# A change to a kernel

A Trainium2 kernel in raw Bass. Each change is traced through the code before it is run; then its result is given, and at the end why.

## The inputs

From the reference program:

~~~python
kernel_name = 'mk_xattn_ffn_d1_seqx_r4_3669d0'
~~~

The reference program's inputs, by name, type and shape:

~~~text
x: float32 [2, 512, 1024]
ctx_4096: float32 [2, 1024, 1024]
L0_xattn_x1_scale: float32 [1]
L0_xattn_x1_zp: float32 [1]
L0_xattn_x2_scale: float32 [1]
L0_xattn_x2_zp: float32 [1]
L0_ffn_W_base: float32 [1024, 1024]
L0_ffn_b_base: float32 [1024]
L0_ffn_W_router: float32 [8, 1024]
L0_ffn_A_stack: float32 [8, 16, 1024]
L0_ffn_B_stack: float32 [8, 1024, 16]
~~~

## The kernel

This version passes the check below. Parts that the changes do not touch are left out, as marked.

~~~python
from contextlib import ExitStack
import concourse.bass as bass
from concourse import mybir
P = 128
ALU = mybir.AluOpType
ACT = mybir.ActivationFunctionType
AX = mybir.AxisListType
F32 = mybir.dt.float32
F32R = mybir.dt.float32r
F16 = mybir.dt.float16
BF16 = mybir.dt.bfloat16
U8 = mybir.dt.uint8
I32 = mybir.dt.int32
U32 = mybir.dt.uint32
OFFSET = 1024.0
OFFSET_PAIR = 0x64006400
MIDDLE = 128.0
EPS = 1e-5
Y_SCALE = 1024.0
W_TOP = 16384.0
FLOOR = 1e-30
EXPONENT = 0x7F800000
RSQRT_SEED = float(0x5F3759DF)
SCALING = 2.0
POWER_SUM = float(268 << 23)
def xattn_ffn(nc, x, ctx_kv, quant, w_t, bias, ar_t, b_t, out):
    B, S, D = x.shape
    T = B * S // P
    K = D // P
    ER = b_t.shape[0]
    EX = 8
    RANK = ER // EX
    AR = ar_t.shape[1] // K
    H = 512
    NH = D // H
    N = B * K
    WARM_UP = 24
    KEEP_WARM = (2, 5, 3)
    RING = 8
    TB = T // B
# ... lines 41 to 45 left out
    with ExitStack() as stack:
        def sb(name, shape, dt):
            return stack.enter_context(nc.sbuf_tensor(name, shape, dt))
        def sem(name):
            return stack.enter_context(nc.semaphore(name))
# ... lines 51 to 60 left out
        ar_raw = sb("ar_raw", [P, K, AR], F32)
# ... lines 62 to 69 left out
        yt_lo = sb("yt_lo", [P, 2, K, P], F16)
# ... lines 71 to 76 left out
        ones16 = sb("ones16", [P, 3 * P], F16)
        ones_b = sb("ones_b", [P, P], BF16)
        diag = sb("diag", [P, 3, P], BF16)
        expert_i = sb("expert_i", [P, EX], I32)
        expert = sb("expert", [P, EX], F32)
# ... lines 82 to 95 left out
        power = sb("power", [P, 3], F32)
        power_w, power_ar = power[:, 0:1], power[:, 1:3]
        scale_ar = sb("scale_ar", [P, 2], F32)
        scale_w = sb("scale_w", [P, 1], F32)
# ... lines 100 to 111 left out
        c2 = sb("c2", [P, EX], F32)
        cw = sb("cw", [P, EX], F32)
        ps = stack.enter_context(nc.psum_tensor("ps", [P, 8, H], F32))
        (s12, d1, z2c, col_scale, col_bias, row_scale, row_shift, centre_1, minus_centre, den_scale,
         w_undo, ratio) = (con[:, i:i + 1] for i in range(12))
        def s1_bank(t):
            return 2 * (t % 2) if t < TB else 6
        def a1_bank(t):
            return 4 + t % 2
        def low_bytes(tile):
            return tile.bitcast(U8)[:, 0:2 * D:2]
        def ar_bank(t):
            return 3 if t == 1 else 2
        COLSUM_BANK = 6
        WARM_BANK = 5
        PEAK_W_BANK = 4
        PEAK_AR_BANK = 2
        YT_BANKS = slice(6, 8)
        OUT_BANK = [4, 0]
        LAST_PIECES = ((0, H), (H, H + H // 2), (H + H // 2, D))
        PEAKS_W = K - 1
        quant_in = sem("quant_in")
        x0_half = sem("x0_half")
        x_in = [sem(f"x_in{t}") for t in range(T)]
        stage_in = [sem(f"stage_in{r}") for r in range(RING)]
        ar_in, b_in, bias_in = sem("ar_in"), sem("b_in"), sem("bias_in")
        stored = sem("stored")
        ident_ready, iota_ready, ident16_ready, ones_ready = (sem(n) for n in ("ident_ready", "iota_ready",
                                                                              "ident16_ready", "ones_ready"))
        a1_filled, a1_rest_filled, a2_first_filled, a2_filled = sem("a1_filled"), sem("a1_rest_filled"), sem("a2_first_filled"), sem("a2_filled")
        consts_ready = sem("consts_ready")
        vec_step = sem("vec_step")
        x_scaled, x_measured, x_quantised = (sem(n) for n in ("x_scaled", "x_measured", "x_quantised"))
        a1_transposed, a1t_ready = sem("a1_transposed"), sem("a1t_ready")
        ctx_ready = sem("ctx_ready")
        stage1_done, x1_summed = sem("stage1_done"), sem("x1_summed")
        colsum_done, corr_ready = sem("colsum_done"), sem("corr_ready")
        x1_ready = sem("x1_ready")
        rows_summed = sem("rows_summed")
        floor_set = sem("floor_set")
        w_peaks, w_diag_ready, w_peaks_spread, w_scale_ready = (sem(n) for n in ("w_peaks", "w_diag_ready",
                                                                              "w_peaks_spread", "w_scale_ready"))
        ar_peaks, ar_diag_ready, ar_peaks_spread, ar_scale_ready = (
            sem(n) for n in ("ar_peaks", "ar_diag_ready", "ar_peaks_spread", "ar_scale_ready"))
        ar_hi_ready, ar_lo_ready = sem("ar_hi_ready"), sem("ar_lo_ready")
        w_hi_ready, w_lo_ready = sem("w_hi_ready"), sem("w_lo_ready")
        b_hi_ready, b_lo_ready = sem("b_hi_ready"), sem("b_lo_ready")
        y_measured, pool_step = sem("y_measured"), sem("pool_step")
        y_scaled, y_ready, y_transposed = sem("y_scaled"), sem("y_ready"), sem("y_transposed")
        first_half_hi, first_half_lo = sem("first_half_hi"), sem("first_half_lo")
        yt_hi_ready, yt_lo_ready = sem("yt_hi_ready"), sem("yt_lo_ready")
        y_hi_ready, y_lo_ready = sem("y_hi_ready"), sem("y_lo_ready")
        yt_hi_in, yt_lo_in = [sem(f"yt_hi_in{i}") for i in range(2)], [sem(f"yt_lo_in{i}") for i in range(2)]
        a1t_in = sem("a1t_in")
        ar_done = sem("ar_done")
        gate_diff, gate_exp, hc_ready = sem("gate_diff"), sem("gate_exp"), sem("hc_ready")
        hc_transposed, hct_hi_ready, hct_lo_ready = sem("hc_transposed"), sem("hct_hi_ready"), sem("hct_lo_ready")
        out_done, bias_added, out_summed = sem("out_done"), sem("bias_added"), sem("out_summed")
        def ctx_staged(n):
            return stage_in[n % RING], 16 if n < K else 48
        def w_staged(k):
            return stage_in[k], 32
        def yt_hi_landed(t):
            return yt_hi_in[t % 2], 16 * (t // 2)
        def yt_lo_landed(t):
            return yt_lo_in[t % 2], 16 * (t // 2)
        block = stack.enter_context(nc.Block())
        @block.sync
        def _(sp):
            def load_x(t):
                sp.dma_start(xs[:, t, :], x_tiles[t]).then_inc(x_in[t], 16)
            def load_ctx(n):
                if n >= K:
                    sp.wait_ge(w_lo_ready, n - K + 1)
                sp.dma_start(stage[:, n % RING, :], ctx_tiles[n]).then_inc(stage_in[n % RING], 16)
            def load_w(k):
                sp.wait_ge(ctx_ready, k + 1)
                sp.dma_start(stage[:, k, :], w_tiles[k]).then_inc(stage_in[k], 16)
            sp.dma_start(xs[:, 0, 0:H], x_tiles[0][:, 0:H]).then_inc(x0_half, 16)
            sp.dma_start(xs[:, 0, H:D], x_tiles[0][:, H:D]).then_inc(x_in[0], 16)
            for n in range(3):
                load_ctx(n)
            load_x(1)
            load_ctx(3)
            load_ctx(4)
            load_x(2)
            load_ctx(5)
            load_ctx(6)
            load_x(3)
            load_ctx(7)
            for k in range(K):
                load_w(k)
            sp.dma_start(ar_raw[:, :, :].rearrange("p k c -> p (k c)"), ar_t).then_inc(ar_in, 16)
            load_x(4)
            sp.dma_start(b_raw[:, :], b_t).then_inc(b_in, 16)
            sp.dma_start(bias_sb[:, :], bias.partition_broadcast(P)).then_inc(bias_in, 16)
            load_x(5)
            load_x(6)
            load_x(7)
            def yt_free(t):
                if t == 2:
                    sp.wait_ge(ar_done, 2)
                else:
                    sp.wait_ge(out_done, t - 1)
            def transpose_y_hi(t):
                yt_free(t)
                sp.wait_ge(y_hi_ready, t - 1)
                sp.dma_start_transpose(yt_hi[:, t % 2, :, :], y_hi[:, :]).then_inc(yt_hi_in[t % 2], 16)
            def transpose_y_lo(t):
                yt_free(t)
                sp.wait_ge(y_lo_ready, t - 1)
                sp.dma_start_transpose(yt_lo[:, t % 2, :, :], y_lo[:, :]).then_inc(yt_lo_in[t % 2], 16)
            def transpose_a1(t):
                sp.wait_ge(x_quantised, t + 1)
                sp.wait_ge(stage1_done, t - 3)
                sp.dma_start_transpose(a1_t[:, t % 4, :, :], a1[:, t, :]).then_inc(a1t_in, 16)
            def store(t):
                sp.wait_ge(out_summed, t + 1)
                sp.dma_start(out_tiles[t], xs[:, t, :]).then_inc(stored, 16)
            for n in range(K, N):
                load_ctx(n)
# ... lines 233 to 243 left out
            for i, (start, end) in enumerate(LAST_PIECES):
                sp.wait_ge(out_summed, T + i)
                sp.dma_start(out_tiles[T - 1][:, start:end], xs[:, T - 1, start:end]).then_inc(stored, 16)
            sp.wait_ge(stored, 16 * (T - 1 + len(LAST_PIECES)))
        @block.gpsimd
        def _(pool):
            def fill(tile):
                return nc.gpsimd.memset(tile.rearrange("p t d -> p (t d)").bitcast(U32), OFFSET_PAIR)
            steps = [0]
            def then(ins):
                steps[0] += 1
                ins.then_inc(pool_step, 1)
                pool.wait_ge(pool_step, steps[0])
            def inverse_root(mv, t):
                w = slice(t, t + 1)
                whole, guess, part = root[:, 0, w], root[:, 1, w], root[:, 2, w]
                then(nc.gpsimd.tensor_scalar(whole, mv[:, w, 1], EPS, None, ALU.add))
                then(nc.gpsimd.tensor_tensor(guess, whole, minus_half[:, w], ALU.pow))
                then(nc.gpsimd.tensor_scalar(part, whole, guess, guess, ALU.mult, ALU.mult))
                then(nc.gpsimd.tensor_scalar(part, part, -0.5, 1.5, ALU.mult, ALU.add))
                return guess, part
            def inverse_roots(mv, w):
                whole, guess, part = root[:, 0, w], root[:, 1, w], root[:, 2, w]
                then(nc.gpsimd.tensor_scalar(whole, mv[:, w, 1], EPS, None, ALU.add))
                then(nc.gpsimd.tensor_tensor(guess, whole, minus_half[:, w], ALU.pow))
                then(nc.gpsimd.tensor_tensor(part, whole, guess, ALU.mult))
                then(nc.gpsimd.tensor_tensor(part, part, guess, ALU.mult))
                then(nc.gpsimd.tensor_scalar(part, part, -0.5, 1.5, ALU.mult, ALU.add))
                then(nc.gpsimd.tensor_tensor(guess, guess, part, ALU.mult))
                return guess
            def scale_x(first, last):
                w = slice(first, last)
                pool.wait_ge(x_measured, last)
                inverse = inverse_roots(mvx, w)
                then(nc.gpsimd.tensor_scalar(q_scale[:, w], inverse, inv_s[:, 0:1], None, ALU.mult))
                then(nc.gpsimd.tensor_tensor(root[:, 2, w], mvx[:, w, 0], q_scale[:, w], ALU.mult))
                nc.gpsimd.tensor_scalar(q_bias[:, w], root[:, 2, w], -1.0, prm[:, 1:2], ALU.mult,
                                        ALU.add).then_inc(x_scaled, last - first)
            def scale_y(t):
                w = slice(t, t + 1)
                pool.wait_ge(y_measured, t + 1)
                guess, part = inverse_root(mvy, t)
                then(nc.gpsimd.tensor_scalar(y_scale[:, w], guess, part, Y_SCALE, ALU.mult, ALU.mult))
                nc.gpsimd.tensor_scalar(y_bias[:, w], mvy[:, w, 0], y_scale[:, w], -1.0, ALU.mult,
                                        ALU.mult).then_inc(y_scaled, 1)
            def make_y(t):
                pool.wait_ge(y_scaled, t + 1)
                pool.wait_ge(y_transposed, t)
                nc.gpsimd.tensor_scalar(y[:, :], xs[:, t, :], y_scale[:, t:t + 1], y_bias[:, t:t + 1], ALU.mult,
                                        ALU.add).then_inc(y_ready, 1)
# ... lines 294 to 316 left out
        def _(act):
            def quantise_ctx(n):
                if n < 4:
                    act.wait_ge(a2_first_filled, n // 2 + 1)
                elif n == 4:
                    act.wait_ge(a2_filled, 1)
                elif n == K:
                    act.wait_ge(colsum_done, 1)
                    act.wait_ge(stage1_done, TB)
                act.wait_ge(*ctx_staged(n))
                nc.scalar.activation(low_bytes(a2[:, n % K, :]), stage[:, n % RING, :], ACT.Identity,
                                     bias=prm[:, 3:4], scale=inv_s[:, 2:3]).then_inc(ctx_ready, 1)
            def make_corr(b):
                act.wait_ge(colsum_done, b + 1)
                nc.scalar.activation(corr[:, b, :].rearrange("p (h n) -> p h n", h=NH),
                                     ps[:, COLSUM_BANK:COLSUM_BANK + NH, :], ACT.Identity,
                                     bias=col_bias, scale=col_scale).then_inc(corr_ready, 1)
            def sum_row(t):
                act.wait_ge(x_quantised, t + 1)
                act.wait_ge(w_peaks, PEAKS_W)
                act.wait_ge(ar_peaks, 2)
                if t >= 2:
                    act.wait_ge(rows_summed, t - 1)
                nc.scalar.activation(junk[:, t % 2, :], a1[:, t, :], ACT.Copy, bias=-OFFSET - MIDDLE,
                                     accum_out=rowsum[:, t:t + 1]).then_inc(rows_summed, 1)
            def peaks_ar():
                act.wait_ge(ar_in, 16)
                act.wait_ge(w_peaks, PEAKS_W)
                nc.scalar.activation(junk[:, 0, :].rearrange("p (k c) -> p k c", k=K), ar_raw[:, :, 0:ER], ACT.Abs,
                                     accum_out=peak_ar[:, 0:1]).then_inc(ar_peaks, 1)
                nc.scalar.activation(junk[:, 1, 0:K * EX].rearrange("p (k c) -> p k c", k=K), ar_raw[:, :, ER:AR],
                                     ACT.Abs, accum_out=peak_ar[:, 1:2]).then_inc(ar_peaks, 1)
            def peak_of_first_w():
                act.wait_ge(*w_staged(0))
                act.wait_ge(*w_staged(1))
                nc.scalar.activation(junk[:, :, :], stage[:, 0:2, :], ACT.Abs,
                                     accum_out=peak_w[:, 0:1]).then_inc(w_peaks, 1)
            def peak_of_w(k):
                act.wait_ge(*w_staged(k))
                act.wait_ge(w_peaks, max(k - 2, 1))
                nc.scalar.activation(junk[:, k % 2, :], stage[:, k, :], ACT.Abs,
                                     accum_out=peak_w[:, k - 1:k]).then_inc(w_peaks, 1)
            def split_ar():
                act.wait_ge(ar_scale_ready, 1)
                for cols, i in ((slice(0, ER), 0), (slice(ER, AR), 1)):
                    nc.scalar.activation(ar_hi[:, :, cols], ar_raw[:, :, cols], ACT.Identity,
                                         scale=scale_ar[:, i:i + 1]).then_inc(ar_hi_ready, 1)
            def split_w(k):
                act.wait_ge(w_scale_ready, 1)
                nc.scalar.activation(w_hi[:, k, :], stage[:, k, :], ACT.Identity,
                                     scale=scale_w[:, 0:1]).then_inc(w_hi_ready, 1)
            def split_b():
                act.wait_ge(b_in, 16)
                nc.scalar.activation(b_hi[:, :], b_raw[:, :], ACT.Copy).then_inc(b_hi_ready, 1)
            def make_y_hi(t):
                act.wait_ge(y_scaled, t + 1)
                if t > 2:
                    act.wait_ge(*yt_hi_landed(t - 1))
                nc.scalar.activation(y_hi[:, :], xs[:, t, :], ACT.Identity, bias=y_bias[:, t:t + 1],
                                     scale=y_scale[:, t:t + 1]).then_inc(y_hi_ready, 1)
            def make_y(t):
                if t == 2:
                    act.wait_ge(y_transposed, 2)
                else:
                    act.wait_ge(y_lo_ready, t - 2)
                nc.scalar.activation(y[:, :], xs[:, t, :], ACT.Identity, bias=y_bias[:, t:t + 1],
                                     scale=y_scale[:, t:t + 1]).then_inc(y_ready, 1)
            def split_first_yt():
                act.wait_ge(y_transposed, 1)
                for h, ready in ((0, first_half_hi), (1, yt_hi_ready)):
                    nc.scalar.activation(yt_hi[:, 0, h * K // 2:(h + 1) * K // 2, :].rearrange("p k c -> p (k c)"),
                                         ps[:, YT_BANKS.start + h, :], ACT.Copy).then_inc(ready, 1)
            def split_yt(t):
                act.wait_ge(y_transposed, t + 1)
                nc.scalar.activation(yt_hi[:, t % 2, :, :].rearrange("p (h k) c -> p h (k c)", h=2),
                                     ps[:, YT_BANKS, :], ACT.Copy).then_inc(yt_hi_ready, 1)
            def gate_weight(t):
                act.wait_ge(gate_diff, t + 1)
                nc.scalar.activation(gate[:, 1:2], gate[:, 0:1], ACT.Exp, scale=ar_undo[:, 0:1]).then_inc(gate_exp, 1)
            def split_hct(t):
                act.wait_ge(hc_transposed, t + 1)
                nc.scalar.activation(hct_hi[:, :], ps[:, ar_bank(t), 0:P], ACT.Copy).then_inc(hct_hi_ready, 1)
            act.dma_start(prm[:, :], quant.partition_broadcast(P)).then_inc(quant_in, 16)
            act.wait_ge(ones_ready, 1)
            nc.scalar.activation(gate[:, 0:1], ones16[:, 0:1], ACT.Copy)
            act.wait_ge(quant_in, 16)
            act.wait_ge(consts_ready, 1)
            for n in range(K):
                quantise_ctx(n)
            act.wait_ge(consts_ready, 2)
            make_corr(0)
            peak_of_first_w()
            for k in range(2, K):
                peak_of_w(k)
            split_first_yt()
            for k in range(K):
                split_w(k)
            split_yt(1)
            peaks_ar()
            quantise_ctx(K)
            split_ar()
            split_b()
            for n in range(K + 1, K + 5):
                quantise_ctx(n)
            quantise_ctx(K + 5)
            gate_weight(0)
            sum_row(0)
            for n in range(K + 6, N):
                quantise_ctx(n)
            make_y_hi(2)
            split_hct(0)
            make_y(2)
            gate_weight(1)
            sum_row(1)
            split_hct(1)
            make_corr(1)
            for t in range(2, T):
                gate_weight(t)
                if t + 1 < T:
                    make_y_hi(t + 1)
                    make_y(t + 1)
                sum_row(t)
                split_hct(t)
        @block.vector
        def _(dve):
            steps = [0]
            def then(ins):
                steps[0] += 1
                ins.then_inc(vec_step, 1)
                dve.wait_ge(vec_step, steps[0])
            def add_corr(t):
                dve.wait_ge(x1_summed, t + 1)
                dve.wait_ge(corr_ready, t // TB + 1)
                nc.vector.tensor_tensor(xs[:, t, :], xs[:, t, :], corr[:, t // TB, :], ALU.add).then_inc(x1_ready, 1)
                dve.wait_ge(x1_ready, t + 1)
            def first_half_y(t):
                nc.vector.bn_stats(bny[:, t, 0, :], xs[:, t, 0:H])
            def second_half_y(t):
                then(nc.vector.bn_stats(bny[:, t, 1, :], xs[:, t, H:D]))
                nc.vector.bn_aggr(mvy[:, t, :], bny[:, t, :, :].rearrange("p a b -> p (a b)")).then_inc(y_measured, 1)
            def make_first_y():
                dve.wait_ge(y_scaled, 1)
                nc.vector.tensor_scalar(y[:, :], xs[:, 0, :], y_scale[:, 0:1], y_bias[:, 0:1], ALU.mult,
                                        ALU.add).then_inc(y_ready, 1)
            def statistics_y(t):
                first_half_y(t)
                second_half_y(t)
            def statistics_x(t):
                dve.wait_ge(x0_half if t == 0 else x_in[t], 16)
                nc.vector.bn_stats(bnx[:, t, 0, :], xs[:, t, 0:H])
                dve.wait_ge(x_in[t], 16)
                then(nc.vector.bn_stats(bnx[:, t, 1, :], xs[:, t, H:D]))
                nc.vector.bn_aggr(mvx[:, t, :], bnx[:, t, :, :].rearrange("p a b -> p (a b)")).then_inc(x_measured, 1)
# ... lines 470 to 488 left out
            def quantise_x(t):
                if t == 4:
                    dve.wait_ge(a1_rest_filled, 1)
                dve.wait_ge(x_scaled, t + 1)
                nc.vector.tensor_scalar(low_bytes(a1[:, t, :]), xs[:, t, :], q_scale[:, t:t + 1],
                                        q_bias[:, t:t + 1], ALU.mult, ALU.add).then_inc(x_quantised, 1)
            def take_a1t(t):
                dve.wait_ge(a1_transposed, t + 1)
                nc.vector.tensor_scalar(a1_t[:, t % 4, :, :].rearrange("p k c -> p (k c)"),
                                        ps[:, a1_bank(t), :].bitcast(F16), minus_centre, None,
                                        ALU.add).then_inc(a1t_ready, 1)
            def centre_a1t(t):
                tile = a1_t[:, t % 4, :, :].rearrange("p k c -> p (k c)")
                dve.wait_ge(a1t_in, 16 * (t - 3))
                nc.vector.tensor_scalar(tile, tile, minus_centre, None, ALU.add).then_inc(a1t_ready, 1)
            def sum_x1(t):
                dve.wait_ge(stage1_done, t + 1)
                dve.wait_ge(x_quantised, t + 1)
                nc.vector.scalar_tensor_tensor(
                    out=xs[:, t, :].rearrange("p (h n) -> p h n", h=NH),
                    in0=ps[:, s1_bank(t):s1_bank(t) + 2, :], scalar=s12,
                    in1=xs[:, t, :].rearrange("p (h n) -> p h n", h=NH),
                    op0=ALU.mult, op1=ALU.add).then_inc(x1_summed, 1)
            def spread_w_peaks():
                dve.wait_ge(w_peaks, PEAKS_W)
                then(nc.vector.tensor_reduce(top_w[:, :], peak_w[:, :], AX.X, ALU.max))
                nc.vector.tensor_scalar(diag[:, 0, :], ident16[:, :], top_w[:, :], None,
                                        ALU.mult).then_inc(w_diag_ready, 1)
            def make_w_scale():
                dve.wait_ge(w_peaks_spread, 1)
                then(nc.vector.tensor_reduce(power_w, ps[:, PEAK_W_BANK, 0:P], AX.X, ALU.max))
                then(nc.vector.tensor_scalar(power_w[:, :].bitcast(I32), power_w[:, :].bitcast(I32), EXPONENT, None,
                                             ALU.bitwise_and))
                nc.vector.tensor_scalar(scale_w[:, :].bitcast(I32), power_w[:, :].bitcast(I32), -1.0, POWER_SUM,
                                        ALU.mult, ALU.add).then_inc(w_scale_ready, 1)
            def spread_ar_peaks():
                dve.wait_ge(ar_peaks, 2)
                for i in range(2):
                    nc.vector.tensor_scalar(diag[:, 1 + i, :], ident16[:, :], peak_ar[:, i:i + 1], None,
                                            ALU.mult).then_inc(ar_diag_ready, 1)
            def make_ar_scale():
                dve.wait_ge(ar_peaks_spread, 1)
                then(nc.vector.tensor_reduce(power_ar,
                                             ps[:, PEAK_AR_BANK, 0:2 * P].rearrange("p (g n) -> p g n", g=2),
                                             AX.X, ALU.max))
                then(nc.vector.tensor_scalar(power_ar[:, :], power_ar[:, :], FLOOR, None, ALU.max))
                then(nc.vector.tensor_scalar(power_ar[:, :].bitcast(I32), power_ar[:, :].bitcast(I32), EXPONENT, None,
                                             ALU.bitwise_and))
                nc.vector.tensor_scalar(scale_ar[:, :].bitcast(I32), power_ar[:, :].bitcast(I32), -1.0, POWER_SUM,
                                        ALU.mult, ALU.add).then_inc(ar_scale_ready, 1)
            def make_undo():
                dve.wait_ge(ar_scale_ready, 1)
                nc.vector.tensor_scalar(ar_undo[:, :], power_ar[:, 1:2], 1.0 / (W_TOP * Y_SCALE), None, ALU.mult)
                nc.vector.tensor_scalar(w_undo, power_w[:, :], 1.0 / (W_TOP * Y_SCALE), None, ALU.mult)
                then(nc.vector.tensor_scalar(ratio, scale_ar[:, 0:1], 1.0 / (W_TOP * SCALING), None, ALU.mult))
                then(nc.vector.tensor_scalar(den_scale, power_w[:, :], ratio, None, ALU.mult))
            def split_ar():
                dve.wait_ge(ar_hi_ready, 2)
                for cols, i in ((slice(0, ER), 0), (slice(ER, AR), 1)):
                    nc.vector.scalar_tensor_tensor(out=ar_lo[:, :, cols], in0=ar_raw[:, :, cols],
                                                   scalar=scale_ar[:, i:i + 1], in1=ar_hi[:, :, cols],
                                                   op0=ALU.mult, op1=ALU.subtract).then_inc(ar_lo_ready, 1)
            def split_w(k):
                dve.wait_ge(w_hi_ready, k + 1)
                nc.vector.scalar_tensor_tensor(out=w_lo[:, k, :], in0=stage[:, k, :], scalar=scale_w[:, 0:1],
                                               in1=w_hi[:, k, :], op0=ALU.mult,
                                               op1=ALU.subtract).then_inc(w_lo_ready, 1)
            def split_b():
                dve.wait_ge(b_hi_ready, 1)
                nc.vector.tensor_tensor(b_lo[:, :], b_raw[:, :], b_hi[:, :].bitcast(F32),
                                        ALU.subtract).then_inc(b_lo_ready, 1)
            def split_first_yt():
                for h, hi_ready, lo_ready in ((0, first_half_hi, first_half_lo), (1, yt_hi_ready, yt_lo_ready)):
                    part = (slice(None), 0, slice(h * K // 2, (h + 1) * K // 2))
                    dve.wait_ge(hi_ready, 1)
                    nc.vector.tensor_tensor(yt_lo[part].rearrange("p k c -> p (k c)"), ps[:, YT_BANKS.start + h, :],
                                            yt_hi[part].rearrange("p k c -> p (k c)"),
                                            ALU.subtract).then_inc(lo_ready, 1)
            def split_yt(t):
                def halves(a):
                    return a.rearrange("p (h k) c -> p h (k c)", h=2)
                dve.wait_ge(yt_hi_ready, t + 1)
                nc.vector.tensor_tensor(halves(yt_lo[:, t % 2, :, :]), ps[:, YT_BANKS, :],
                                        halves(yt_hi[:, t % 2, :, :]), ALU.subtract).then_inc(yt_lo_ready, 1)
            def make_y_lo(t):
                dve.wait_ge(y_hi_ready, t - 1)
                dve.wait_ge(y_ready, t + 1)
                if t > 2:
                    dve.wait_ge(*yt_lo_landed(t - 1))
                nc.vector.tensor_tensor(y_lo[:, :], y[:, :], y_hi[:, :], ALU.subtract).then_inc(y_lo_ready, 1)
            def gate_tile(t):
                logits = ps[:, ar_bank(t), ER:AR]
                dve.wait_ge(ar_done, t + 1)
                then(nc.vector.max(top[:, :], logits))
                nc.vector.tensor_scalar(gate[:, 0:1], top[:, 1:2], top[:, 0:1], None,
                                        ALU.subtract).then_inc(gate_diff, 1)
                then(nc.vector.max_index(top_i[:, :], top[:, :], logits))
                then(nc.vector.tensor_copy(top_f[:, :], top_i[:, :]))
                dve.wait_ge(gate_exp, t + 1)
                then(nc.vector.tensor_scalar(gate[:, 2:3], gate[:, 1:2], 1.0, den_scale, ALU.add, ALU.mult))
                then(nc.vector.reciprocal(gate[:, 3:4], gate[:, 2:3]))
                nc.vector.tensor_scalar(c1[:, :], expert[:, :], top_f[:, 0:1], gate[:, 3:4], ALU.is_equal, ALU.mult)
                then(nc.vector.tensor_scalar(gate[:, 4:5], gate[:, 1:2], gate[:, 3:4], None, ALU.mult))
                then(nc.vector.tensor_scalar(c2[:, :], expert[:, :], top_f[:, 1:2], gate[:, 4:5],
                                             ALU.is_equal, ALU.mult))
                then(nc.vector.tensor_tensor(cw[:, :], c1[:, :], c2[:, :], ALU.add))
                if t > 0:
                    dve.wait_ge(hc_transposed, t)
                nc.vector.tensor_tensor(hc[:, :].rearrange("p (e r) -> p e r", e=EX),
                                        ps[:, ar_bank(t), 0:ER].rearrange("p (e r) -> p e r", e=EX),
                                        cw[:, :].unsqueeze(2).to_broadcast([P, EX, RANK]),
                                        ALU.mult).then_inc(hc_ready, 1)
            def split_hct(t):
                dve.wait_ge(hct_hi_ready, t + 1)
                nc.vector.tensor_tensor(hct_lo[:, :], ps[:, ar_bank(t), 0:P], hct_hi[:, :].bitcast(F32),
                                        ALU.subtract).then_inc(hct_lo_ready, 1)
            def add_bias(t):
                dve.wait_ge(rows_summed, t + 1)
                then(nc.vector.tensor_scalar(row_term[:, t:t + 1], rowsum[:, t:t + 1], row_shift, row_scale,
                                             ALU.add, ALU.mult))
                dve.wait_ge(y_ready, t + 1)
                dve.wait_ge(bias_in, 16)
                nc.vector.scalar_tensor_tensor(out=xs[:, t, :], in0=xs[:, t, :], scalar=row_term[:, t:t + 1],
                                               in1=bias_sb[:, :], op0=ALU.add, op1=ALU.add).then_inc(bias_added, 1)
            def sum_out(t):
                dve.wait_ge(out_done, t + 1)
                dve.wait_ge(bias_added, t + 1)
                nc.vector.scalar_tensor_tensor(
                    out=xs[:, t, :].rearrange("p (h n) -> p h n", n=H),
                    in0=ps[:, OUT_BANK[t % 2]:OUT_BANK[t % 2] + NH, :], scalar=w_undo,
                    in1=xs[:, t, :].rearrange("p (h n) -> p h n", n=H),
                    op0=ALU.mult, op1=ALU.add).then_inc(out_summed, 1)
            nc.vector.memset(ones16[:, :], 1.0).then_inc(ones_ready, 1)
            nc.vector.memset(ones_b[:, :], 1.0).then_inc(ones_ready, 1)
            nc.vector.memset(a2[:, 0:2, :].rearrange("p t d -> p (t d)").bitcast(U32),
                             OFFSET_PAIR).then_inc(a2_first_filled, 1)
            nc.vector.memset(peak_w[:, PEAKS_W:K], FLOOR).then_inc(floor_set, 1)
            dve.wait_ge(ident_ready, 2)
            nc.vector.tensor_copy(ident16[:, :], ident[:, :]).then_inc(ident16_ready, 1)
# ... lines 628 to 634 left out
            nc.vector.tensor_scalar(z2c, prm[:, 3:4], OFFSET, None, ALU.add)
            then(nc.vector.tensor_scalar(centre_1, prm[:, 1:2], 0.0, 255.0, ALU.max, ALU.min))
            then(nc.vector.tensor_copy(con_i[:, :], centre_1))
            then(nc.vector.tensor_copy(centre_1, con_i[:, :]))
# ... lines 639 to 649 left out
            take_a1t(0)
            statistics_x(2)
            quantise_x(1)
            statistics_x(3)
            take_a1t(1)
            dve.wait_ge(iota_ready, 1)
            nc.vector.tensor_copy(expert[:, :], expert_i[:, :])
            sum_x1(0)
            quantise_x(2)
            quantise_x(3)
            take_a1t(2)
            add_corr(0)
            statistics_y(0)
            take_a1t(3)
            sum_x1(1)
            make_first_y()
            add_corr(1)
            dve.wait_ge(floor_set, 1)
            spread_w_peaks()
            first_half_y(1)
            make_w_scale()
            second_half_y(1)
            split_first_yt()
            sum_x1(2)
            sum_x1(3)
            for k in range(4):
                split_w(k)
            split_yt(1)
            split_w(4)
            spread_ar_peaks()
            split_w(5)
            make_ar_scale()
            split_w(6)
            split_w(7)
            split_ar()
            make_undo()
            add_corr(2)
            statistics_y(2)
            split_b()
            gate_tile(0)
            statistics_x(4)
            split_hct(0)
            make_y_lo(2)
            gate_tile(1)
            quantise_x(4)
            add_bias(0)
            split_hct(1)
            sum_out(0)
            add_corr(3)
            statistics_y(3)
            centre_a1t(4)
            gate_tile(2)
            add_bias(1)
            for t in range(2, T):
                if t > 2:
                    gate_tile(t)
                    if t + 2 < T:
                        centre_a1t(t + 2)
                sum_out(t - 1)
                if t + 1 < T:
                    make_y_lo(t + 1)
                if t + 3 < T:
                    statistics_x(t + 3)
                if t + 2 < T:
                    sum_x1(t + 2)
                split_hct(t)
                add_bias(t)
                if t + 3 < T:
                    quantise_x(t + 3)
                if t + 2 < T:
                    add_corr(t + 2)
                    statistics_y(t + 2)
            last = T - 1
            dve.wait_ge(bias_added, T)
            for start, end in LAST_PIECES:
                dve.wait_ge(out_done, T + start // H)
                nc.vector.scalar_tensor_tensor(
                    out=xs[:, last, start:end],
                    in0=ps[:, OUT_BANK[1] + start // H, start % H:start % H + end - start],
                    scalar=w_undo, in1=xs[:, last, start:end],
                    op0=ALU.mult, op1=ALU.add).then_inc(out_summed, 1)
        @block.tensor
        def _(pe):
            def keep_warm(n):
                for _ in range(n):
                    nc.tensor.matmul(ps[:, WARM_BANK, 0:3 * P], ones16[:, 0:P], ones16[:, :], start=True, stop=True)
            def transpose_a1(t):
                pe.wait_ge(x_quantised, t + 1)
                if t >= 2:
                    pe.wait_ge(a1t_ready, t - 1)
                bank = ps[:, a1_bank(t), :].bitcast(F16)
                for k in range(K):
                    last = nc.tensor.transpose(bank[:, k * P:(k + 1) * P], a1[:, t, k * P:(k + 1) * P], ident16[:, :])
                last.then_inc(a1_transposed, 1)
            def column_sums(b, k):
                pe.wait_ge(ctx_ready, b * K + k + 1)
                for h in range(NH):
                    last = nc.tensor.matmul(ps[:, COLSUM_BANK + h, :], ones16[:, 0:P],
                                            a2[:, k, h * H:(h + 1) * H], start=k == 0, stop=k == K - 1)
                if k == K - 1:
                    last.then_inc(colsum_done, 1)
            def product(t, k):
                n = t // TB * K + k
                pe.wait_ge(ctx_ready, n + 1)
                for h in range(NH):
                    last = nc.tensor.matmul(ps[:, s1_bank(t) + h, :], a1_t[:, t % 4, k, :],
                                            a2[:, k, h * H:(h + 1) * H], start=k == 0, stop=k == K - 1)
                if k == K - 1:
                    last.then_inc(stage1_done, 1)
            def late_product(t):
                pe.wait_ge(a1t_ready, t + 1)
                pe.wait_ge(corr_ready, 2)
                pe.wait_ge(x1_summed, t)
                for k in range(K):
                    product(t, k)
            def transpose_y(t):
                pe.wait_ge(y_ready, t + 1)
                bank = YT_BANKS.start
                for k in range(K):
                    last = nc.tensor.transpose(ps[:, bank + k // 4, (k % 4) * P:(k % 4 + 1) * P],
                                               y[:, k * P:(k + 1) * P], ident[:, :])
                last.then_inc(y_transposed, 1)
            def transpose_hc(t):
                pe.wait_ge(hc_ready, t + 1)
                nc.tensor.transpose(ps[:, ar_bank(t), 0:P], hc[:, :], ident[:, :]).then_inc(hc_transposed, 1)
            def narrow(t):
                dst = ps[:, ar_bank(t), 0:AR]
                p = t % 2
                for k in range(K):
                    nc.tensor.matmul(dst, yt_hi[:, p, k, :], ar_hi[:, k, :], start=k == 0, stop=False)
                    nc.tensor.matmul(dst, yt_hi[:, p, k, :], ar_lo[:, k, :], start=False, stop=False)
                    last = nc.tensor.matmul(dst, yt_lo[:, p, k, :], ar_hi[:, k, :], start=False, stop=k == K - 1)
                last.then_inc(ar_done, 1)
            def lora(t, halves=range(NH), stop=False):
                pe.wait_ge(hct_lo_ready, t + 1)
                for part, rhs in ((hct_hi, b_hi), (hct_hi, b_lo), (hct_lo, b_hi)):
                    for h in halves:
                        ins = nc.tensor.matmul(ps[:, OUT_BANK[t % 2] + h, :], part[:, :], rhs[:, h * H:(h + 1) * H],
                                               start=False, stop=stop and part is hct_lo)
                if stop:
                    ins.then_inc(out_done, 1)
            def wide(t, k, stop, halves=range(NH), parts=(0, 1, 2)):
                p = t % 2
                hi, lo = yt_hi[:, p, k, :], yt_lo[:, p, k, :]
                every = ((hi, w_hi), (hi, w_lo), (lo, w_hi))
                for i in parts:
                    part, rhs = every[i]
                    for h in halves:
                        ins = nc.tensor.matmul(ps[:, OUT_BANK[p] + h, :], part, rhs[:, k, h * H:(h + 1) * H],
                                               start=k == 0 and i == 0, stop=stop and i == 2)
                if stop:
                    ins.then_inc(out_done, 1)
            pe.wait_ge(ones_ready, 2)
            for _ in range(WARM_UP):
                nc.tensor.matmul(ps[:, COLSUM_BANK, 0:3 * P], ones16[:, 0:P], ones16[:, :], start=True, stop=True)
            column_sums(0, 0)
            keep_warm(KEEP_WARM[0])
# ... lines 807 to 809 left out
            transpose_a1(0)
            column_sums(0, 2)
            keep_warm(KEEP_WARM[2])
            for t in range(TB):
                pe.wait_ge(a1t_ready, t + 1)
                if t >= 2:
                    pe.wait_ge(x1_summed, t - 1)
                for k in range(K):
                    product(t, k)
                    if t == 0 and k >= 3:
                        column_sums(0, k)
                    if t + 1 < TB and k == 4:
                        transpose_a1(t + 1)
                    if t == TB - 1 and k == 1:
                        transpose_y(0)
                    if t == TB - 1 and k == 2:
                        pe.wait_ge(w_diag_ready, 1)
                        nc.tensor.matmul(ps[:, PEAK_W_BANK, 0:P], ones_b[:, :], diag[:, 0, :],
                                         start=True, stop=True).then_inc(w_peaks_spread, 1)
            for k in range(K):
                pe.wait_ge(w_hi_ready, k + 1)
                wide(0, k, False, parts=(0,))
                if k == 0:
                    pe.wait_ge(first_half_lo, 1)
                wide(0, k, False, parts=(2,))
                if k == 2:
                    pe.wait_ge(yt_lo_ready, 1)
                    transpose_y(1)
            pe.wait_ge(x1_summed, TB)
            pe.wait_ge(yt_hi_ready, 2)
            for k in range(K):
                wide(1, k, False, parts=(0,))
            pe.wait_ge(ar_diag_ready, 2)
            nc.tensor.matmul(ps[:, PEAK_AR_BANK, 0:2 * P], ones_b[:, :],
                             diag[:, 1:3, :].rearrange("p g n -> p (g n)"),
                             start=True, stop=True).then_inc(ar_peaks_spread, 1)
            pe.wait_ge(yt_lo_ready, 2)
            for k in range(K):
                wide(1, k, False, parts=(2,))
            for k in range(K):
                pe.wait_ge(w_lo_ready, k + 1)
                wide(0, k, False, parts=(1,))
            pe.wait_ge(ar_lo_ready, 2)
            narrow(0)
            narrow(1)
            for k in range(K):
                wide(1, k, False, parts=(1,))
                if k == 5:
                    transpose_hc(0)
            for k in range(K):
                column_sums(1, k)
                if k == 3:
                    pe.wait_ge(b_lo_ready, 1)
                    lora(0, stop=True)
            transpose_hc(1)
            lora(1, stop=True)
            for t in range(2, T - 1):
                pe.wait_ge(*yt_hi_landed(t))
                pe.wait_ge(*yt_lo_landed(t))
                narrow(t)
                pe.wait_ge(out_summed, t - 1)
                for k in range(K):
                    wide(t, k, k == K - 1)
                    if k == 2 and t + 2 < T:
                        late_product(t + 2)
                    if k == 3:
                        transpose_hc(t)
                    if k == 5:
                        lora(t)
            last = T - 1
            pe.wait_ge(*yt_hi_landed(last))
            pe.wait_ge(*yt_lo_landed(last))
            narrow(last)
            pe.wait_ge(out_summed, last - 1)
            for h in range(NH):
                for k in range(K):
                    wide(last, k, False, [h])
                    if h == 0 and k == 5:
                        transpose_hc(last)
                lora(last, [h], stop=True)
def kernel(x, ctx_4096, L0_xattn_x1_scale, L0_xattn_x1_zp, L0_xattn_x2_scale, L0_xattn_x2_zp,
           L0_ffn_W_base, L0_ffn_b_base, L0_ffn_W_router, L0_ffn_A_stack, L0_ffn_B_stack):
# ... lines 892 to 894 left out
    D = x.shape[-1]
# ... lines 896 to 898 left out
    arrays = {
# ... lines 900 to 902 left out
        "w_t": np.transpose(L0_ffn_W_base), "bias": L0_ffn_b_base,
        "ar_t": np.reshape(ar, (P, -1)),
        "b_t": np.reshape(np.transpose(L0_ffn_B_stack, (0, 2, 1)), (experts * rank, D)),
    }
    arrays = {name: np.ascontiguousarray(a) for name, a in arrays.items()}
    nc = bacc.Bacc("TRN2", target_bir_lowering=False, num_devices=1)
    args = {name: nc.dram_tensor(f"in_{name}", a.shape, mybir.dt.from_np(a.dtype), kind="ExternalInput").ap()
            for name, a in arrays.items()}
    args["out"] = nc.dram_tensor("out_dram", x.shape, F32, kind="ExternalOutput").ap()
# ... lines 912 to 915 left out
~~~

## The check

Each version is built for the chip and then run in the instruction-level simulator with its race detector on. The run must end, and the outputs must be finite and agree with the reference within bounds. A version can fail by a data race, a semaphore race, a deadlock, NaN or inf, wrong values, a read of memory that it has not written, or a refusal by the build. The simulator fills memory that was never written with NaN and refuses most reads of bytes that still belong to an earlier tile. The race detector takes semaphore waits and drains, with what follows from them, as order. Queue order serves between TensorE's matmuls and transposes, except in the row-tile case below; on another engine it does not order a compute instruction's write after an earlier compute instruction's read, whatever the distance. It also counts as data races, when nothing orders them, two engines on one PSUM bank and 32-partition quadrant, reads included; two matmuls from different row tiles of one tiling mode into one bank and quadrant; and two Pool instructions in which different Q7 cores both read or both write the same 16 partitions, the cores being counted from each operand's start partition. A wait on an engine's compute instruction covers its earlier compute instructions. Most reads of SBUF or PSUM bytes last written under another tensor's name are refused, padding included.

## Change 1, to the kernel above

~~~diff
--- before.py
+++ after.py
@@ -663,13 +663,12 @@
             take_a1t(3)
             sum_x1(1)
             make_first_y()
-            add_corr(1)
             dve.wait_ge(floor_set, 1)
             spread_w_peaks()
-            first_half_y(1)
             make_w_scale()
-            second_half_y(1)
             split_first_yt()
+            add_corr(1)
+            statistics_y(1)
             sum_x1(2)
             sum_x1(3)
             for k in range(4):
@@ -685,8 +684,8 @@
             make_undo()
             add_corr(2)
             statistics_y(2)
+            gate_tile(0)
             split_b()
-            gate_tile(0)
             statistics_x(4)
             split_hct(0)
             make_y_lo(2)
@@ -832,35 +831,30 @@
                 if k == 0:
                     pe.wait_ge(first_half_lo, 1)
                 wide(0, k, False, parts=(2,))
-                if k == 2:
+                if k == 5:
                     pe.wait_ge(yt_lo_ready, 1)
                     transpose_y(1)
             pe.wait_ge(x1_summed, TB)
             pe.wait_ge(yt_hi_ready, 2)
             for k in range(K):
                 wide(1, k, False, parts=(0,))
-            pe.wait_ge(ar_diag_ready, 2)
-            nc.tensor.matmul(ps[:, PEAK_AR_BANK, 0:2 * P], ones_b[:, :],
-                             diag[:, 1:3, :].rearrange("p g n -> p (g n)"),
-                             start=True, stop=True).then_inc(ar_peaks_spread, 1)
             pe.wait_ge(yt_lo_ready, 2)
             for k in range(K):
                 wide(1, k, False, parts=(2,))
+            pe.wait_ge(ar_lo_ready, 2)
+            narrow(0)
             for k in range(K):
                 pe.wait_ge(w_lo_ready, k + 1)
                 wide(0, k, False, parts=(1,))
-            pe.wait_ge(ar_lo_ready, 2)
-            narrow(0)
             narrow(1)
             for k in range(K):
                 wide(1, k, False, parts=(1,))
-                if k == 5:
-                    transpose_hc(0)
             for k in range(K):
                 column_sums(1, k)
                 if k == 3:
-                    pe.wait_ge(b_lo_ready, 1)
-                    lora(0, stop=True)
+                    transpose_hc(0)
+            pe.wait_ge(b_lo_ready, 1)
+            lora(0, stop=True)
             transpose_hc(1)
             lora(1, stop=True)
             for t in range(2, T - 1):
~~~

### Trace

1. The hunks, in order.
 - DVE, first: `add_corr(1)` moves below `split_first_yt()`. The split pair `first_half_y(1)` / `second_half_y(1)` becomes `statistics_y(1)` there. Touched: `xs[:, 1]`, `bny`, `mvy`, `x1_ready`, `y_measured`.
 - DVE, second: `gate_tile(0)` moves ahead of `split_b()`. Touched: bank 2, `gate`, `hc`, `b_lo`.
 - PE: `transpose_y(1)` moves from k == 2 to k == 5 (banks 6 and 7).
 - PE: `pe.wait_ge(ar_diag_ready, 2)` and the matmul into `PEAK_AR_BANK` (bank 2), with its increment of `ar_peaks_spread`, are deleted.
 - PE: `narrow(0)` and its wait on `ar_lo_ready` move before `wide(0, k, False, parts=(1,))`.
 - PE: `transpose_hc(0)` moves into the column sums after k = 3. `lora(0, stop=True)` moves after k = 7.

2. Does DVE still get through the first hunk? `add_corr(1)` waits for `x1_summed` 2 and `corr_ready` 1; `sum_x1(1)` stands above it, and ACT runs `make_corr(0)` early. `split_first_yt` needs `first_half_hi`, hence `y_transposed` 1. PE issues `transpose_y(0)` at t = 3, k = 1, needing `y_ready` 1 from `make_first_y()`, still above. The t = 3 gate `x1_summed` >= 2 is met by `sum_x1(1)`. At t = 3, k = 2 PE waits for `w_diag_ready`, which `spread_w_peaks()` supplies, and then supplies `w_peaks_spread`. No cycle here.

3. Does tile 1 of y arrive for `transpose_y(1)` at k = 5? `statistics_y(1)` raises `y_measured` to 2. Pool's `scale_y` and `make_y` are printed, but their call order is partly left out. `make_y(1)` needs `y_scaled` 2 and `y_transposed` 1, both obtainable from the printed work. Its banks 6 and 7 are free once `pe.wait_ge(yt_lo_ready, 1)` passes, since that DVE split reads them after ACT's copies. This closes as far as the printed lines reach.

4. Who now increments `ar_peaks_spread`? The only printed increment was the deleted `start=True, stop=True).then_inc(ar_peaks_spread, 1)`. The diff adds no replacement, and the hunk offsets (663 to 663, 685 to 684, 832 to 831) leave no unseen addition. The unprinted PE lines 807 to 809 are unchanged, and sit before `transpose_a1(0)`, long before `diag[:, 1:3]` exists. The consumer survives: `make_ar_scale` begins `dve.wait_ge(ar_peaks_spread, 1)`. With the count at 0, that wait is never met.

5. Is that wait reached, and what stops behind it? DVE runs `split_w(0)` to `split_w(3)`, `split_yt(1)`, `split_w(4)`, `spread_ar_peaks()` and `split_w(5)`. ACT's `split_w` calls need only the W scale. `split_yt(1)` needs `y_transposed` 2. `peaks_ar()` then raises `ar_peaks` to 2, so `spread_ar_peaks()` completes and raises `ar_diag_ready` to 2, which nobody now awaits. After `split_w(5)`, `w_lo_ready` is 6 and DVE stops in `make_ar_scale`.

6. ACT runs `quantise_ctx(K)`: `colsum_done` 1, `stage1_done` 4 and the load gated by `w_lo_ready` 1 are all met. It then stops at `act.wait_ge(ar_scale_ready, 1)`, whose increment ends the function in which DVE is stuck. PE passes `yt_lo_ready` 2 and stops at the moved `pe.wait_ge(ar_lo_ready, 2)`: the DVE `split_ar()` is behind `make_ar_scale()`. SP's `load_ctx(14)` wants `w_lo_ready` 7 and stops too. No engine can supply the missing increment.

7. Could an access conflict come first? `narrow(0)` into bank 2 would follow `x1_summed` 4, so `sum_x1(3)` has finished reading banks 2 and 3. Early `wide(0)` in banks 4 and 5 follows `w_hi_ready`, which itself follows the DVE peak read of bank 4. `wide(1)` in banks 0 and 1 follows `x1_summed` 4. The Trainium skill's rule on engines sharing a PSUM bank and quadrant is kept at each.

8. The later moves, were they reached: `gate_tile(0)` needs `gate_exp` 1, which ACT issues after context tile 13, whose load needs `w_lo_ready` 6. `split_b` needs only `b_hi_ready`. `transpose_hc(0)` after k = 3 needs `ctx_ready` 12, available before `gate_weight(0)`. `lora(0)` after k = 7 needs 16 context tiles, which ACT quantises before `split_hct(0)`. No second cycle appears.

9. The ranking has one certain fault. The producer of `ar_peaks_spread` is gone while its consumer remains, on every schedule. The forecast is a hang with DVE in `make_ar_scale`, ACT in `split_ar` and PE before `narrow(0)`; no race was found ahead of it.

Verdict before the run: it deadlocks (chance of passing: 2 in 100).

### Result

The version failed with a data race.

~~~text
RaceCondition: Single-core race (core 0)
READ(yt_lo) without proper synchronization with prior op WRITE(yt_lo) which is DVE instruction #71, but this READ is only synchronized with DVE instructions through #70.
Prior Instruction I-725 : DVE TensorTensor wait:S[yt_hi_ready]>=1 out=[dt.float16@yt_lo_set+512:[[2048, 128], [1, 512]]] in=[dt.float32@ps_set+3584:[[4096, 128], [1, 512]], dt.float16@yt_hi_set+512:[[2048, 128], [1, 512]]] op=AluOpType.subtract  update:S[yt_lo_ready]++1
Current Instruction I-1409 :  PE Matmult out=[dt.float32@ps_set+2048:[[4096, 128], [1, 512]]] in=[dt.float16@w_hi_set+4096:[[8192, 128], [1, 512]], dt.float16@yt_lo_set+512:[[2048, 128], [1, 128]]] start_tensor_calc=False stop_tensor_calc=False tile_size=(128, 128) tile_position=(0, 0) 
~~~

## Trying a fix

DVE I-725 is the second pass of `split_first_yt`: it writes `yt_lo` from element 512, k = 4 to 7 of slot 0, and raises `yt_lo_ready` to 1. PE I-1409 reads `yt_lo_set+512` with `w_hi_set+4096`, so it is `wide(0, 4, False, parts=(2,))`, into bank 4. PE has only waited for `first_half_lo`, which covers DVE #70. The change moved `pe.wait_ge(yt_lo_ready, 1)` with `transpose_y(1)` from k == 2 to the end of k == 5, behind the reads at k = 4 and 5. The wait must precede part 2 of k = 4; the transpose can stay at k == 5. Separately, step 4's missing producer stands: `make_ar_scale` awaits `ar_peaks_spread`, whose only printed increment was deleted. Its matmul must return after `x1_summed` 4 and before `pe.wait_ge(ar_lo_ready, 2)`; its old place satisfies both.

~~~diff
--- before.py
+++ after.py
@@ -831,7 +831,8 @@
                 if k == 0:
                     pe.wait_ge(first_half_lo, 1)
+                if k == K // 2:
+                    pe.wait_ge(yt_lo_ready, 1)
                 wide(0, k, False, parts=(2,))
                 if k == 5:
-                    pe.wait_ge(yt_lo_ready, 1)
                     transpose_y(1)
             pe.wait_ge(x1_summed, TB)
@@ -839,4 +840,8 @@
             for k in range(K):
                 wide(1, k, False, parts=(0,))
+            pe.wait_ge(ar_diag_ready, 2)
+            nc.tensor.matmul(ps[:, PEAK_AR_BANK, 0:2 * P], ones_b[:, :],
+                             diag[:, 1:3, :].rearrange("p g n -> p (g n)"),
+                             start=True, stop=True).then_inc(ar_peaks_spread, 1)
             pe.wait_ge(yt_lo_ready, 2)
             for k in range(K):
~~~

The wait now precedes every second-half `yt_lo` read and still orders `transpose_y(1)` behind the DVE reads of banks 6 and 7. The restored matmul ends the hang; `narrow(0)` overwrites bank 2 only after `ar_lo_ready` 2, hence after DVE's peak read. `narrow(1)` still follows the last `wide(0)`, so `ar_done` 2 still frees slot 0. The later gate and column-sum moves close in count. Left-out Pool and DVE lines are the remaining risk. Chance of passing: 90 in 100.

The patched version passed the check.

The run confirms the patch as a whole, in the simulator; it was not run on a chip. The moved wait cures the race, and `transpose_y(1)` keeps its place at k == 5. The end of k == 3 would have served too. The restored matmul gives up the change's deletion, the part that left `ar_peaks_spread` without a producer. No run tested either hunk alone, and no run showed the hang itself.

## Why change 1 failed

The deciding rule is the check's: a read needs a wait or an explicit drain, or what follows from one, that covers the write of those same bytes. The Trainium skill agrees, in its architecture overview, that engines run in parallel and synchronise only through semaphores. `w_hi_ready` counts ACT work and does not cover DVE's subtraction. In the passing kernel the wait at k == 2 came before `transpose_y(1)` and before every part 2 read of `yt_lo` at k = 4 to 7. In the changed version a chip could multiply bytes of `yt_lo` that DVE has not yet written; how often was not measured.

The trace in hindsight. Step 1 listed only `transpose_y(1)` as moving from k == 2 to k == 5 and left out the wait that moves with it. What step 3 says of banks 6 and 7 holds, but it stopped short. It took `pe.wait_ge(yt_lo_ready, 1)` only as the guard that frees banks 6 and 7 for `transpose_y(1)`, and did not ask what else the wait ordered. Walking `wide(0, k, False, parts=(2,))` trip by trip against `slice(h * K // 2, (h + 1) * K // 2)` would have shown the reads that the slide exposed. Step 7 checked PSUM banks only and visited no SBUF read, so step 9's claim that no race was found ahead of the hang rested on an incomplete search. Its ranking named one fault where the change had two, and its forecast named a hang where the run stops first at the race.

Steps 4 to 6 stand on the printed code. The hang they derive was not run, because PE meets k = 4 before `pe.wait_ge(ar_lo_ready, 2)` and the detector stops there. The patched version does not have it, since the matmul that increments `ar_peaks_spread` is back.

To carry over. When a wait moves later inside an unrolled loop, list every read between its old and new place and find which increment covers each slice, since a wait placed for a bank may also guard SBUF data for later trips.
